# A change to a kernel

A Trainium2 kernel in raw Bass. Each change is traced through the code before it is run; then its result is given, and at the end why.

## The inputs

From the reference program:

~~~python
kernel_name = 'mk_xattn_seq_d4_seqx_r4_c09a52'
~~~

The reference program's inputs, by name, type and shape:

~~~text
x: float32 [8, 112, 256]
ctx_1024: float32 [8, 375, 256]
mask_Bx1xSxS2_ff0: float32 [8, 1, 112, 375]
L0_xattn_sa_ln_g: float32 [256]
L0_xattn_sa_ln_b: float32 [256]
L0_xattn_sa_in_w: float32 [768, 256]
L0_xattn_sa_in_b: float32 [768]
L0_xattn_sa_out_w: float32 [256, 256]
L0_xattn_sa_out_b: float32 [256]
L0_xattn_ca_q_ln_g: float32 [256]
L0_xattn_ca_q_ln_b: float32 [256]
L0_xattn_ca_kv_ln_g: float32 [256]
L0_xattn_ca_kv_ln_b: float32 [256]
L0_xattn_ca_in_w: float32 [768, 256]
L0_xattn_ca_in_b: float32 [768]
L0_xattn_ca_out_w: float32 [256, 256]
L0_xattn_ca_out_b: float32 [256]
L0_xattn_moe_ln_g: float32 [256]
L0_xattn_moe_ln_b: float32 [256]
L0_xattn_router_w: float32 [8, 256]
L0_xattn_router_b: float32 [8]
L0_xattn_e_fc1_w: float32 [8, 1024, 256]
L0_xattn_e_fc1_b: float32 [8, 1024]
L0_xattn_e_fc2_w: float32 [8, 256, 1024]
L0_xattn_e_fc2_b: float32 [8, 256]
L1_xattn_ln1a_g: float32 [256]
L1_xattn_ln1a_b: float32 [256]
L1_xattn_ln1b_g: float32 [256]
L1_xattn_ln1b_b: float32 [256]
L1_xattn_ln2a_g: float32 [256]
L1_xattn_ln2a_b: float32 [256]
L1_xattn_ln2b_g: float32 [256]
L1_xattn_ln2b_b: float32 [256]
L1_xattn_sa_qw: float32 [256, 256]
L1_xattn_sa_qb: float32 [256]
L1_xattn_sa_kw: float32 [256, 256]
L1_xattn_sa_kb: float32 [256]
L1_xattn_sa_vw: float32 [256, 256]
L1_xattn_sa_vb: float32 [256]
L1_xattn_sa_pw: float32 [256, 256]
L1_xattn_sa_pb: float32 [256]
L1_xattn_ca_qw: float32 [256, 256]
L1_xattn_ca_qb: float32 [256]
L1_xattn_ca_kw: float32 [256, 256]
L1_xattn_ca_kb: float32 [256]
L1_xattn_ca_vw: float32 [256, 256]
L1_xattn_ca_vb: float32 [256]
L1_xattn_ca_pw: float32 [256, 256]
L1_xattn_ca_pb: float32 [256]
L1_xattn_m1_w1: float32 [256, 1024]
L1_xattn_m1_b1: float32 [1024]
L1_xattn_m1_w2: float32 [1024, 256]
L1_xattn_m1_b2: float32 [256]
L1_xattn_m2_w1: float32 [256, 1024]
L1_xattn_m2_b1: float32 [1024]
L1_xattn_m2_w2: float32 [1024, 256]
L1_xattn_m2_b2: float32 [256]
L2_xattn_s1: float32 [256]
L2_xattn_wq_c: float32 [256, 16, 64]
L2_xattn_wk_c: float32 [256, 4, 64]
L2_xattn_wv_c: float32 [256, 4, 64]
L2_xattn_wo_c: float32 [1024, 256]
L2_xattn_s2: float32 [256]
L2_xattn_w1_1: float32 [256, 2048]
L2_xattn_w2_1: float32 [1024, 256]
L2_xattn_s3: float32 [256]
L2_xattn_wq_s: float32 [256, 16, 64]
L2_xattn_wk_s: float32 [256, 4, 64]
L2_xattn_wv_s: float32 [256, 4, 64]
L2_xattn_wo_s: float32 [1024, 256]
L2_xattn_s4: float32 [256]
L2_xattn_w1_2: float32 [256, 2048]
L2_xattn_w2_2: float32 [1024, 256]
L3_xattn_ln1_w: float32 [256]
L3_xattn_ln2_w: float32 [256]
L3_xattn_Wq: float32 [256, 1024]
L3_xattn_Wk: float32 [256, 256]
L3_xattn_Wv: float32 [256, 256]
L3_xattn_Wo: float32 [1024, 256]
L3_xattn_Wgate: float32 [256, 1024]
L3_xattn_Wup: float32 [256, 1024]
L3_xattn_Wdown: float32 [1024, 256]
~~~

## The kernel

This version passes the check below. Parts that the changes do not touch are left out, as marked.

~~~python
from contextlib import ExitStack
import numpy as np
import concourse.bass as bass
from concourse import mybir
F32 = mybir.dt.float32
I32 = mybir.dt.int32
F32R = mybir.dt.float32r
ALU = mybir.AluOpType
ACT = mybir.ActivationFunctionType
AX_X = mybir.AxisListType.X
P = 128
B, S, D = 8, 112, 256
T = 375
KC, KP = 3, 125
H, HG = 16, 4
DC = D // P
E, FF = 8, 1024
FC = FF // P
HALF = B // 2 * S
NEG = -1.0e30
SCHEDULES = {
    "L0_sa": dict(
        plan={1: ["XT"], 2: ["Q", "K0"], 3: ["V0"]},
        dve={0: ["norm"], 2: ["spread"], 3: ["stats"]},
# ... lines 25 to 44 stand in the diff
        dve={0: ["norm"], 3: ["ksq"], 4: ["kss"], 5: ["qsq"], 6: ["qss", "rsq"], 7: ["qsc", "ksc"]},
        pool={},
        out_step=3, lag=2, s_banks=4, t_banks=2, w_banks=[7, 5], out_bank=7),
    "L2_sa": dict(
        plan={0: ["XT", "QP0", "QP1"], 1: ["KP0", "V0"], 2: ["QT0", "QT1", "KT1"], 3: ["KT0"]},
        dve={0: ["norm"], 1: ["qsq", "qss", "ksq", "kss", "rsq", "qsc", "ksc"]},
        pool={},
        out_step=2, lag=1, s_banks=2, t_banks=2, w_banks=[7, 5, 2], out_bank=3),
    "L3_ca": dict(
        plan={1: ["XT"], 2: ["QP0"], 3: ["QP1"], 5: ["CT0"], 6: ["CT1"], 7: ["KP0"], 8: ["KP1"], 9: ["V0"],
# ... lines 55 to 57 left out
        out_step=6, lag=3, s_banks=2, t_banks=2, w_banks=[7, 3], out_bank=2),
}
class Attn:
    def __init__(self, name, dh, cross, kind, eps, norm_ctx=False, mask=None, qk=None, qkv_bias=False, out_bias=None,
                 reads_ctx=False):
        self.name, self.dh, self.cross, self.kind, self.eps = name, dh, cross, kind, eps
        self.norm_ctx, self.mask, self.qk, self.qkv_bias, self.out_bias = norm_ctx, mask, qk, qkv_bias, out_bias
        self.reads_ctx = reads_ctx
        self.nk = T if cross else S
        self.kp = KP if cross else S
        self.kc = KC if cross else 1
        self.cq = H * dh // P
        self.keys_first = qk == "norm"
        self.heads = 1 if cross and not self.keys_first else HG
        self.units = 4 * self.kc if self.keys_first else H // self.heads
# ... lines 73 to 79 stand in the diff
        self.s_banks, self.t_banks, self.w_banks, self.out_bank = (plan[x] for x in ("s_banks", "t_banks", "w_banks", "out_bank"))
        self.pieces = [x for s in sorted(self.plan) for x in self.plan[s]]
        self.bank_of = {x: i % len(self.w_banks) for i, x in enumerate(self.pieces)}
        self.early = [x for s in sorted(self.plan) if s < self.out_step for x in self.plan[s]]
    def in_bank(self, bank, before=None):
        end = len(self.pieces) if before is None else self.pieces.index(before)
# ... lines 86 to 107 left out
        self.i, self.o = i, o
    def __add__(self, k):
        return Batch(self.i, self.o + k)
def parity(m):
    return (m if isinstance(m, int) else m.o) % 2
# ... lines 113 to 119 stand in the diff
        if isinstance(blk, Attn):
            at["w"] += B * len(blk.pieces)
            for w in range(4):
                at[f"w{w}"] += B * blk.in_bank(w)
            at["out"] += B
# ... lines 125 to 132 stand in the diff
            at["o"] += B * blk.no
            at["qk"] += B * bool(blk.qk)
            at["ctx"] += B // 2 * (blk.cross or blk.reads_ctx)
            at["mask"] += B // 2 * (blk.mask == "input")
            at["wat"] += 1
# ... lines 138 to 148 left out
def columns():
    at, n = {}, 0
    def put(name, width):
        nonlocal n
        at[name] = n
        n += width
    for blk in BLOCKS:
# ... lines 156 to 158 left out
        if isinstance(blk, Attn):
            if blk.norm_ctx:
                put(blk.name + "_cg", DC)
                if blk.kind == "ln":
                    put(blk.name + "_cb", DC)
            if blk.qkv_bias:
                for x in "qkv":
                    put(blk.name + "_b" + x, DC)
        elif blk.act == "gelu" and blk.experts == 1:
# ... lines 168 to 173 stand in the diff
    put("sinq", 64)
    put("cosk", KC * 64)
    put("sink", KC * 64)
    put("earlier", E * E)
    put("rw", DC * E)
    return at, n
COL, NCOL = columns()
# ... lines 181 to 184 left out
def build(nc, x, ctx, mask, consts, rows, b2, rbias, attn_w, mlp_w, out):
    with ExitStack() as es:
        def sb(name, shape, dt=F32):
            return es.enter_context(nc.sbuf_tensor(name, shape, dt))
        def sem(name):
            return es.enter_context(nc.semaphore(name))
        X = sb("X", [S, B, D])
# ... lines 192 to 197 left out
        xn = sb("xn", [S, D])
        qs = sb("qs", [P, DC, S])
        wat = sb("wat", [P, 5 * FF])
        wml = sb("wml", [P, 8 * FF + 2 * FC])
        vz = sb("vz", [P, 2, KC * H * 32])
        stat = sb("stat", [KP, KC * B, 6])
        ctx_mean, ctx_var = sb("ctx_mean", [KP, KC * B])[:, :], sb("ctx_var", [KP, KC * B])[:, :]
        ctx_rstd = {kind: sb("ctx_rstd_" + kind, [KP, KC * B])[:, :] for kind in ("ln", "rms")}
        var = sb("var", [P, 32])
# ... lines 207 to 214 stand in the diff
                     cn=KC * D, hT=DC * S, cT=DC * T, qt=FF, kt=KC * D, sq=FF)
        arena = sb("arena", [P, sum(sizes.values())])
        view, a0 = {}, 0
        for k, n in sizes.items():
            view[k] = arena[:, a0:a0 + n]
            a0 += n
        qz = view["qz"].rearrange("p (t h s) -> p t h s", t=2, h=H)
# ... lines 222 to 227 stand in the diff
        hT = view["hT"].rearrange("p (c s) -> p c s", c=DC)
        cT = view["cT"].rearrange("p (c k) -> p c k", c=DC)
        qt, sq = view["qt"], view["sq"]
        kt = view["kt"].rearrange("p (k d) -> p k d", k=KC)
        G = arena[:, 0:FC * B * S].rearrange("p (f n) -> p f n", f=FC)
# ... lines 233 to 257 left out
        ones = sb("ones", [P, 64])
        ps = es.enter_context(nc.psum_tensor("ps", [P, 8, 512], F32))
        S_BANK, T_BANK, O_BANK, W_BANK = 0, 4, 6, 7
        L_BANK = 4
        cs = lambda name, n=1, p=P: cst[0:p, COL[name]:COL[name] + n]
        ident = cs("ident", P)
        loaded = sem("loaded")
        wat_loaded = [sem("wat_loaded0"), sem("wat_loaded1")]
        wml_loaded = [sem("wml_loaded0"), sem("wml_loaded1")]
        ctx_loaded = [sem("ctx_loaded0"), sem("ctx_loaded1")]
        mask_loaded = [sem("mask_loaded0"), sem("mask_loaded1")]
        stored = sem("stored")
        zeroed = sem("zeroed")
        w_full = sem("w_full")
        w_done = [sem(f"w_done{w}") for w in range(4)]
        out_full, out_done = sem("out_full"), sem("out_done")
        ctx_read = sem("ctx_read")
        xn_ready, cn_ready = sem("xn_ready"), sem("cn_ready")
        spread = sem("spread")
        qk_ready = sem("qk_ready")
        kr_ready = sem("kr_ready")
        rope_step = sem("rope_step")
        scored, masked, maxed = sem("scored"), sem("masked"), sem("maxed")
# ... lines 281 to 286 stand in the diff
        w_split, h_split = sem("w_split"), sem("h_split")
        taken = sem("taken")
        step = sem("step")
        f_full, f_act, f_done = sem("f_full"), sem("f_act"), sem("f_done")
        fu_read = sem("fu_read")
        h_full, h_done = sem("h_full"), sem("h_done")
        gate_full, gate_exp, gate_ready = sem("gate_full"), sem("gate_exp"), sem("gate_ready")
        gt_full, gt_done = sem("gt_full"), sem("gt_done")
        block = es.enter_context(nc.Block())
        PREV_CROSS = {}
        last = None
        for n, blk in enumerate(BLOCKS):
# ... lines 299 to 319 left out
        def mlp_weights(n, half=None):
# ... lines 321 to 323 left out
            w1 = wml[:, o:o + DC * w1n].rearrange("p (k n) -> p k n", k=DC)
            o += DC * w1n
            w2 = wml[:, o:o + FC * D].rearrange("p (f n) -> p f n", f=FC)
# ... lines 327 to 355 left out
        def count(base, per, b, k=0):
            if isinstance(b, int):
                return b * per + (base + k)
            return b.i * (2 * per) + max(b.o * per + base + k, 1)
        def more(b):
            return not isinstance(b, int) or b < B - 1
        def lagged(b, s, lag, units):
            b, s = (b, s - lag) if s >= lag else (b + -1, s - lag + units)
            return None if isinstance(b, int) and not 0 <= b < B else (b, s)
        def steps(b, blk, lag):
            return range(lag if isinstance(b, int) and b == B else blk.units)
        def evacuated(blk, st, m, name):
            w = blk.bank_of[name]
            return w_done[w], count(st[f"w{w}"], blk.in_bank(w), m, blk.in_bank(w, name) + 1)
        def wait_evacuated(eng, blk, st, m, names):
            for w in range(len(blk.w_banks)):
# ... lines 372 to 381 stand in the diff
            eng.wait_ge(s, value)
        @block.sync
        def _(sp):
            def load_attn(n):
                blk, o = BLOCKS[n], wat_at(n)
# ... lines 387 to 390 left out
                sp.dma_start(wat[:, o:o + attn_width(blk)], attn_w[n]).then_inc(wat_loaded[i % 2], 16)
            def load_mlp(n):
# ... lines 393 to 396 left out
                sp.dma_start(wml[:, WH * half:WH * half + mlp_width(blk)], mlp_w[n]).then_inc(wml_loaded[half], 16)
            def load_context(n):
# ... lines 399 to 408 left out
                for m in range(B):
# ... lines 410 to 413 left out
                    elif m >= 2:
                        if blk.norm_ctx:
                            sp.wait_ge(cn_ready, st["cn"] + m - 1)
                        else:
                            sp.wait_ge(w_full, st["w"] + (m - 2) * np_ + blk.pieces.index("CT1") + 1)
                        if blk.mask == "input":
                            sp.wait_ge(masked, st["masked"] + (m - 1) * blk.units)
# ... lines 421 to 424 left out
            sp.dma_start(bias_rows[:, :, :], rows.partition_broadcast(P)).then_inc(loaded, 16)
# ... lines 426 to 449 left out
        def _(pe):
            def attention(n):
                blk, st = BLOCKS[n], START[n]
                np_, units, gu, lag = len(blk.pieces), blk.units, blk.gu, blk.lag
                wq, wk, wv, wo = attn_weights(n)
                mm = nc.tensor.matmul
                def piece(m, name, outs_before):
                    par, half = parity(m), pair(m)
                    W_BANK = blk.w_banks[blk.bank_of[name]]
# ... lines 459 to 471 left out
                    elif name in ("CT0", "CT1"):
                        c = int(name[2])
                        if blk.norm_ctx:
                            pe.wait_ge(cn_ready, count(st["cn"], 1, m, 1))
                        else:
                            pe.wait_ge(ctx_loaded[par], half * 16 + (st["ctx"] * 16 + 16))
# ... lines 478 to 506 left out
                    elif name in ("QT0", "QT1"):
                        i = int(name[2])
                        if i == 0:
                            pe.wait_ge(qk_ready, count(st["qk"], 1, m, 1))
# ... lines 511 to 513 left out
                    elif name in ("KT0", "KT1"):
                        c = int(name[2])
                        if c == 0:
                            pe.wait_ge(*((kr_ready, count(0, 1, m, 1)) if blk.qk == "rope" else (qk_ready, count(st["qk"], 1, m, 1))))
                        for q in range(blk.kc):
                            last = nc.tensor.transpose(ps[:, W_BANK, q * blk.kp:(q + 1) * blk.kp],
                                                       kt[0:blk.kp, q, c * P:(c + 1) * P], ident[0:blk.kp, 0:blk.kp])
                    last.then_inc(w_full, 1)
# ... lines 522 to 530 stand in the diff
                        g, q = divmod(s, blk.kc)
                        mm(ps[0:blk.kp, S_BANK + s % blk.s_banks, 0:HG * S], kT[:, parity(b), g // 2, q * blk.kp:(q + 1) * blk.kp],
                           qz[:, parity(b), HG * g:HG * (g + 1)], start=True, stop=True).then_inc(scored, 1)
                        return
                    for i in range(blk.heads):
                        u = s * blk.heads + i
                        last = mm(ps[0:S, S_BANK + s % blk.s_banks, i * blk.nk:(i + 1) * blk.nk],
# ... lines 538 to 543 stand in the diff
                    buf = probs[0:S, s % blk.nprobs]
                    for i in range(blk.heads):
                        for q in range(blk.kc):
                            o = (i * blk.kc + q) * S
                            last = nc.tensor.transpose(ps[0:blk.kp, T_BANK + s % blk.t_banks, o:o + S],
                                                       buf[:, i * blk.nk + q * blk.kp:i * blk.nk + (q + 1) * blk.kp],
# ... lines 550 to 556 stand in the diff
                    else:
                        pe.wait_ge(exped, count(st["unit"], units, b, g + 1))
                    par = parity(b)
                    if g == blk.wg - 1:
                        wait(pe, o_done, count(st["o"], blk.no, b))
                        wait_evacuated(pe, blk, st, b, [x for x in blk.pieces if x[0] == "V"])
                    if g == 3 and blk.no == 2:
                        pe.wait_ge(o_done, count(st["o"], blk.no, b, 1))
                    kp = blk.kp
# ... lines 566 to 581 left out
                    last.then_inc(av_done, 1)
                def project(b, prep):
                    pe.wait_ge(o_done, count(st["o"], blk.no, b, blk.no))
                    if blk.out_bank in blk.w_banks:
                        k = sum(blk.bank_of[x] == 0 for x in blk.early) if more(prep + -1) else 0
                        wait(pe, w_done[0], count(st["w0"], blk.in_bank(0), prep, k))
# ... lines 588 to 590 left out
                pe.wait_ge(wat_loaded[st["wat"] % 2], 16 * (st["wat"] // 2 + 1))
                for k, name in enumerate(blk.pieces):
                    piece(0, name, None)
                    if k == 0:
                        wait(pe, out_done, st["out"])
                def body(b):
                    for s in steps(b, blk, blk.out_step + 1):
# ... lines 598 to 610 stand in the diff
                            for name in blk.plan.get(s, []):
                                piece(b + 1, name, count(st["out"], 1, b) if name not in blk.early else None)
                batches(pe, body)
            def feed_forward(n):
                blk, st = BLOCKS[n], START[n]
                mm = nc.tensor.matmul
                glu = blk.act != "gelu"
                def turn_tokens(b2_):
                    pe.wait_ge(xn_ready, st["xn"] + b2_ + 1)
                    if b2_ == B // 2 - 1:
                        wait(pe, out_done, st["out"])
# ... lines 622 to 628 left out
                if blk.experts > 1:
                    pe.wait_ge(h_done, st["hh"] + B // 2)
# ... lines 631 to 655 left out
                def expert(base_f, base_o, base_w, w2):
                    for f in range(FC):
                        pe.wait_ge(w_split, base_w + (f + 1))
                        for half in range(2):
                            t = 2 * f + half
                            if f == 0:
                                pe.wait_ge(h_split, st["hs"] + 2 * (half + 1))
# ... lines 663 to 669 left out
                            else:
                                wait(pe, f_done, base_f + (t - 1))
# ... lines 672 to 697 left out
        def _(act):
            go = nc.scalar.activation
            def attention(n):
                blk, st = BLOCKS[n], START[n]
                np_, units, lag, nk = len(blk.pieces), blk.units, blk.lag, blk.nk
                kp = blk.kp
                def piece(m, name):
                    par, k = parity(m), blk.pieces.index(name)
                    if name == "Q" and not blk.cross:
                        return
# ... lines 708 to 714 stand in the diff
                        for c in range(DC):
                            bias = cs(blk.name + "_b", DC)[:, c:c + 1] if blk.kind == "ln" else 0.0
                            last = go(hT[:, c], W[:, c * S:(c + 1) * S], ACT.Identity, bias=bias,
                                      scale=cs(blk.name + "_g", DC)[:, c:c + 1])
                    elif name in ("CT0", "CT1"):
                        c = int(name[2])
                        if blk.norm_ctx:
                            bias = cs(blk.name + "_cb", DC)[:, c:c + 1] if blk.kind == "ln" else 0.0
# ... lines 723 to 725 left out
                    elif name in ("K0", "K1"):
                        for i, c in enumerate([int(name[1])] if blk.cross else range(DC)):
                            last = go(kT[:, par, c, 0:nk], W[:, i * S:i * S + nk], ACT.Identity,
                                      bias=cs(blk.name + "_bk", DC)[:, c:c + 1])
# ... lines 730 to 755 left out
                def exps(b, s):
                    if blk.keys_first:
                        act.wait_ge(scored, count(st["unit"], units, b, s + 1))
                        g, q = divmod(s, blk.kc)
                        wait(act, av_done, count(st["group"], 2, b, g // 2 - 1))
# ... lines 761 to 774 stand in the diff
                        for c in range(DC):
                            last = go(oT[:, c], ps[:, O_BANK, c * S:(c + 1) * S], ACT.Identity,
                                      bias=cs(blk.name + "_bv", DC)[:, c:c + 1])
                    else:
                        last = go(oT[:, 4 * o:4 * o + 4], ps[:, O_BANK, 0:4 * S].rearrange("p (r s) -> p r s", s=S), ACT.Copy)
                    last.then_inc(o_done, 1)
                for name in blk.pieces:
                    piece(0, name)
                def body(b):
# ... lines 784 to 791 stand in the diff
                            elif blk.no == 2 and g % 2 == 1:
                                evacuate(at[0], g // 2)
                        if more(b):
                            for name in blk.plan.get(s, []):
                                piece(b + 1, name)
                batches(act, body)
            def feed_forward(n):
                blk, st = BLOCKS[n], START[n]
                def keep_tokens(b2_):
                    act.wait_ge(h_full, st["hh"] + b2_ + 1)
                    for c in range(DC):
                        bias = cs(blk.name + "_b", DC)[:, c:c + 1] if blk.kind == "ln" else 0.0
# ... lines 804 to 808 left out
                if blk.experts > 1:
                    act.wait_ge(gate_exp, 1)
                    go(lexp, rank, ACT.Exp).then_inc(gate_exp, 1)
# ... lines 812 to 815 left out
                def expert(base_f, base_o, b1):
                    for f in range(FC):
                        for half in range(2):
# ... lines 819 to 821 left out
                            if blk.act == "gelu":
                                if t == 0:
                                    act.wait_ge(out_full, base_o)
                                go(G[:, f, cols], ps[:, t % 4, 0:HALF], ACT.Gelu, bias=b1[:, f:f + 1]).then_inc(f_done, 1)
                            elif blk.act == "silu":
                                if t >= 2:
                                    act.wait_ge(f_done, base_f + (t - 1))
                                go(ta[:, t % 2], ps[:, 2 * (t % 2), 0:HALF], ACT.Silu).then_inc(f_act, 1)
                            else:
                                act.wait_ge(fu_read, base_f2 + (t + 1))
                                go(tb[:, t % 2], ta[:, t % 2], ACT.Sigmoid, scale=1.702).then_inc(f_act, 1)
# ... lines 833 to 848 left out
        def _(dve):
# ... lines 850 to 866 left out
            def context_statistics(link):
                k = KC * B
                me, mo, ve, vo = (stat[0:KP, :, j] for j in (1, 4, 2, 5))
                spread, t, a = ctx_var[:, :], newton[0:KP, 0:k], var[0:KP, 0:k]
# ... lines 871 to 905 left out
            def attention(n):
                blk, st = BLOCKS[n], START[n]
                np_, units, lag, nk, kp = len(blk.pieces), blk.units, blk.lag, blk.nk, blk.kp
                gu = blk.gu
# ... lines 910 to 912 left out
                def extra(name, m, link):
# ... lines 914 to 962 left out
                    elif name == "ksc":
                        k3 = kt[0:kp, 0:blk.kc].rearrange("p k (h d) -> p (k h) d", d=64)
                        v.tensor_tensor(k3, k3, rstd[0:kp, H:H + 4 * blk.kc].unsqueeze(2).broadcast_to([kp, 4 * blk.kc, 64]),
                                        ALU.mult).then_inc(qk_ready, 1)
                    elif name in ("kr0", "kr1", "kr2", "kr3"):
                        k4 = kt[0:KP].rearrange("p k (h d) -> p k h d", d=64)
                        s4 = sq[0:KP, 0:KC * D].rearrange("p (k h d) -> p k h d", k=KC, d=64)
                        for q in range(KC):
                            cos = cs("cosk", KC * 64, KP)[:, q * 64:(q + 1) * 64].unsqueeze(1)
                            sin = cs("sink", KC * 64, KP)[:, q * 64:(q + 1) * 64].unsqueeze(1)
                            if name == "kr0":
                                if q == 0:
                                    dve.wait_ge(*evacuated(blk, st, m, "KP1"))
# ... lines 976 to 985 left out
                def maxima(b, s):
                    par, half = parity(b), pair(b)
                    dve.wait_ge(scored, count(st["unit"], units, b, s + 1))
                    src = ps[0:S, S_BANK + s % blk.s_banks, 0:blk.heads * nk].rearrange("p (h k) -> p h k", k=nk)
                    if blk.mask:
                        wait(dve, exped, count(st["unit"], units, b, s - 1))
                        if blk.mask == "input":
                            if s == 0:
                                dve.wait_ge(mask_loaded[par], half * 16 + 16)
                            add = mask_sb[:, par].unsqueeze(1)
                        else:
                            add = cs("causal", S, S).unsqueeze(1).broadcast_to([S, HG, S])
                        dst = ms[0:S, s % 2, 0:blk.heads * nk].rearrange("p (h k) -> p h k", k=nk)
                        v.tensor_tensor(dst, src, add, ALU.add).then_inc(masked, 1)
# ... lines 1000 to 1009 stand in the diff
                    wait(dve, av_done, count(st["group"], 4 // blk.wg, b, g - 3 if blk.wg == 1 else g // 2 - 1))
                    T_ = ps[0:kp, T_BANK + s % blk.t_banks]
                    if blk.cross:
                        last = v.tensor_copy(pT[0:kp, g % 4, :, s % HG], T_[:, 0:KC * S].rearrange("p (k s) -> p k s", s=S))
                    else:
                        last = v.tensor_copy(pT[0:kp, g % 4, 0], T_[:, 0:HG * S].rearrange("p (h s) -> p h s", s=S))
                    last.then_inc(turned, 1)
                def add_chunks(b, s):
# ... lines 1018 to 1020 left out
                    dve.wait_ge(exped, count(st["unit"], units, b, s + 1))
# ... lines 1022 to 1025 left out
                    else:
                        dve.wait_ge(part_summed, count(0, 4, b, g + 1))
                        v.tensor_tensor(psums[0:kp, g], psums[0:kp, g], new, ALU.add).then_inc(summed, 1)
                def divide(b, p):
                    dve.wait_ge(av_done, count(st["group"], 2, b, p + 1))
                    v.reciprocal(inverse, ps[:, L_BANK, 0:HG * S]).then_inc(inverted, 1)
                    dve.wait_ge(inverted, count(st["pair"], 2, b, p + 1))
                    v.tensor_tensor(oT[:, 4 * p:4 * p + 4], ps[:, O_BANK, 0:HG * S].rearrange("p (r s) -> p r s", s=S),
                                    inverse.rearrange("p (r s) -> p r s", s=S), ALU.mult).then_inc(o_done, 1)
                def update(b):
                    dve.wait_ge(out_full, count(st["out"], 1, b, 1))
                    W = ps[0:S, blk.out_bank, 0:D]
                    if blk.out_bias is not None:
                        links[0](v.tensor_tensor(xo[:, 0], W, bias_rows[0:S, blk.out_bias], ALU.add))
                        v.tensor_tensor(xs(b), xo[:, 0], xs(b), ALU.add).then_inc(out_done, 1)
                    else:
                        v.tensor_tensor(xs(b), W, xs(b), ALU.add).then_inc(out_done, 1)
# ... lines 1043 to 1054 left out
                def body(b):
# ... lines 1056 to 1061 left out
                    links[0] = link
                    if blk.reads_ctx and b == B - 1:
                        dve.wait_ge(ctx_read, B)
                        context_statistics(context)
                        link = links[0] = Links(context.base + context.k)
# ... lines 1067 to 1081 stand in the diff
                            if b == B - 1 or b == B:
                                take_updated(b + -1)
                                tail = Links(links[0].base + links[0].k)
                                statistics(tail, n + 1, 0 if b == B - 1 else B - 1, b)
                                after[0] += tail.k
                        if more(b):
# ... lines 1088 to 1097 left out
            def feed_forward(n):
# ... lines 1099 to 1104 left out
                def split_tokens():
                    for b2_ in range(B // 2):
                        tokens = slice(2 * b2_ * S, (2 * b2_ + 2) * S)
                        dve.wait_ge(h_done, st["hh"] + b2_ + 1)
# ... lines 1109 to 1111 left out
                if blk.experts > 1:
# ... lines 1113 to 1117 left out
                    v.tensor_tensor(rank, logits, lmax.unsqueeze(2).broadcast_to([S, B, E]), ALU.subtract).then_inc(gate_exp, 1)
# ... lines 1119 to 1157 left out
                if blk.act != "gelu":
                    ba, bf = GLU_BASE[n]
                    for t in range(2 * FC):
                        f, half = t // 2, t % 2
                        cols = slice(half * HALF, (half + 1) * HALF)
                        dve.wait_ge(f_full, st["ff"] + t + 1)
                        g_ps, u_ps = ps[:, 2 * (t % 2), 0:HALF], ps[:, 2 * (t % 2) + 1, 0:HALF]
                        if blk.act == "swiglu":
# ... lines 1166 to 1170 left out
                            v.tensor_tensor(G[:, f, cols], tc[:, t % 2], tb[:, t % 2], ALU.mult).then_inc(f_done, 1)
                        else:
                            dve.wait_ge(f_act, ba + t + 1)
                            v.tensor_tensor(G[:, f, cols], u_ps, ta[:, t % 2], ALU.mult).then_inc(f_done, 1)
                for b in range(B):
                    dve.wait_ge(out_full, st["out"] + b + 1)
                    W = ps[0:S, T_BANK + b % 2, 0:D]
                    if blk.out_bias is not None:
                        link(v.tensor_tensor(xo[:, b % 2], W, bias_rows[0:S, blk.out_bias], ALU.add))
                        v.tensor_tensor(X[:, b], xo[:, b % 2], X[:, b], ALU.add).then_inc(out_done, 1)
                    else:
                        v.tensor_tensor(X[:, b], W, X[:, b], ALU.add).then_inc(out_done, 1)
# ... lines 1183 to 1198 left out
            for n, blk in enumerate(BLOCKS):
                wait(dve, out_done, START[n]["out"])
                (attention if isinstance(blk, Attn) else feed_forward)(n)
        @block.gpsimd
        def _(pool):
            pool.memset(ones[:, :], 1.0)
            pool.memset(vz[:, :, :], 0.0).then_inc(zeroed, 1)
            def attention(n):
                blk, st = BLOCKS[n], START[n]
# ... lines 1208 to 1215 stand in the diff
                    if k == 0:
                        pool.wait_ge(*evacuated(blk, st, m, "QP1"))
                    if k < 2:
                        d, o = slice(32 * k, 32 * k + 32), slice(32 - 32 * k, 64 - 32 * k)
                        ins = pool.tensor_tensor(sr3[:, :, d], q3[:, :, o], sin[:, :, d].broadcast_to([S, H, 32]), ALU.mult)
                    elif k < 4:
# ... lines 1222 to 1224 left out
                        ins = pool.tensor_tensor(q3[:, h], q3[:, h], cos.broadcast_to([S, 8, 64]), ALU.mult)
                    else:
# ... lines 1227 to 1229 left out
                        ins = pool.tensor_tensor(q3[:, h], q3[:, h], sr3[:, h], ALU.add)
                    if k < 4:
                        ins.then_inc(rope_step, 1)
                    elif k == 5:
                        ins.then_inc(qk_ready, 1)
# ... lines 1235 to 1251 stand in the diff
                width = 1 if BLOCKS[n].act == "gelu" else 2
                for f in range(FC):
                    hi, lo = chunk_parts(f, width)
                    w = w1.rearrange("p k (v n) -> p k v n", v=width)[:, :, :, f * P:(f + 1) * P]
                    wait(pool, f_full, base_f + (2 * f - 2))
                    one = ones[:, 0:1].unsqueeze(1).unsqueeze(1).broadcast_to([P, DC, width, P])
                    pool.tensor_tensor(hi, w, one, ALU.mult).then_inc(w_rounded, 1)
# ... lines 1259 to 1282 left out
def kernel(**inputs):
# ... lines 1284 to 1300 left out
    for blk, pre in (("L0_sa", "sa"), ("L0_ca", "ca")):
# ... lines 1302 to 1304 left out
    consts = np.zeros((P, NCOL), np.float32)
    def put(name, block_):
        consts[:block_.shape[0], COL[name]:COL[name] + block_.shape[1]] = block_
    for name, val in vec.items():
        put(name, pack_columns(val))
# ... lines 1310 to 1315 stand in the diff
    angle = np.arange(T, dtype=np.float32)[:, None] * inv_freq[None]
    cos = np.concatenate([np.cos(angle)] * 2, 1).astype(np.float32)
    sin = np.concatenate([-np.sin(angle), np.sin(angle)], 1).astype(np.float32)
    put("cosq", cos[:S])
    put("sinq", sin[:S])
    put("cosk", cos.reshape(KC, KP, 64).transpose(1, 0, 2).reshape(KP, -1))
    put("sink", sin.reshape(KC, KP, 64).transpose(1, 0, 2).reshape(KP, -1))
    put("earlier", np.tile((np.arange(E)[None] < np.arange(E)[:, None]).astype(np.float32).reshape(1, -1), (P, 1)))
    put("rw", chunked(np.ascontiguousarray(a[L0 + "router_w"].T)))
    arrays = {
        "x": a["x"], "ctx": a["ctx_1024"], "mask": a["mask_Bx1xSxS2_ff0"].reshape(B, S, T), "consts": consts,
        "rows": np.stack([a[L0 + "sa_out_b"], a[L0 + "ca_out_b"], a[L1 + "sa_pb"], a[L1 + "m1_b2"], a[L1 + "ca_pb"], a[L1 + "m2_b2"]]),
        "b2": a[L0 + "e_fc2_b"], "rbias": np.tile(a[L0 + "router_b"], B),
# ... lines 1329 to 1341 left out
    w1, w2, b1 = a[L0 + "e_fc1_w"], a[L0 + "e_fc2_w"], a[L0 + "e_fc1_b"]
# ... lines 1343 to 1357 left out
    got = run_bass_kernel_spmd(nc, [feeds], core_ids=[0])
    return got.results[0]["out_x"]
~~~

## The check

Each version is built for the chip and then run in the instruction-level simulator with its race detector on. The run must end, and the outputs must be finite and agree with the reference within bounds. A version can fail by a data race, a semaphore race, a deadlock, NaN or inf, wrong values, a read of memory that it has not written, or a refusal by the build. The simulator fills memory that was never written with NaN and refuses most reads of bytes that still belong to an earlier tile. The race detector takes semaphore waits and drains, with what follows from them, as order. Queue order serves between TensorE's matmuls and transposes, except in the row-tile case below; on another engine it does not order a compute instruction's write after an earlier compute instruction's read, whatever the distance. It also counts as data races, when nothing orders them, two engines on one PSUM bank and 32-partition quadrant, reads included; two matmuls from different row tiles of one tiling mode into one bank and quadrant; and two Pool instructions in which different Q7 cores both read or both write the same 16 partitions, the cores being counted from each operand's start partition. A wait on an engine's compute instruction covers its earlier compute instructions. Most reads of SBUF or PSUM bytes last written under another tensor's name are refused, padding included.

## Change 1, to the kernel above

~~~diff
--- before.py
+++ after.py
@@ -25,20 +25,20 @@
         pool={},
         out_step=3, lag=2, s_banks=2, t_banks=1, w_banks=[7, 2, 5], out_bank=3),
     "L0_ca": dict(
-        plan={2: ["XT"], 4: ["CT0"], 8: ["CT1"], 10: ["Q"], 12: ["K0"], 13: ["K1"], 14: ["V0"], 15: ["V1"]},
-        dve={0: ["norm"], 2: ["cnorm"]},
-        pool={12: ["spread0"], 14: ["spread1"]},
-        out_step=6, lag=3, s_banks=2, t_banks=2, w_banks=[7, 3, 2], out_bank=7),
+        plan={1: ["XT"], 2: ["CT0"], 3: ["CT1"], 5: ["Q"], 9: ["K0"], 10: ["K1"], 13: ["V0"], 14: ["V1"]},
+        dve={0: ["norm"], 1: ["cnorm"]},
+        pool={7: ["spread"]},
+        out_step=7, lag=4, s_banks=4, t_banks=2, w_banks=[7], out_bank=7),
     "L1_sa": dict(
         plan={1: ["XT"], 2: ["Q", "K0"], 3: ["V0"]},
         dve={0: ["norm"], 2: ["spread"]},
         pool={},
         out_step=3, lag=2, s_banks=2, t_banks=2, w_banks=[7, 2], out_bank=3),
     "L1_ca": dict(
-        plan={3: ["XT"], 5: ["CT0"], 6: ["CT1"], 9: ["Q"], 12: ["K0"], 13: ["K1"], 14: ["V0"], 15: ["V1"]},
+        plan={1: ["XT"], 2: ["CT0"], 3: ["CT1"], 5: ["Q"], 9: ["K0"], 10: ["K1"], 13: ["V0"], 14: ["V1"]},
         dve={0: ["norm"]},
-        pool={11: ["spread1"], 13: ["spread0"]},
-        out_step=6, lag=3, s_banks=2, t_banks=2, w_banks=[7, 3, 2], out_bank=7),
+        pool={7: ["spread"]},
+        out_step=7, lag=4, s_banks=4, t_banks=2, w_banks=[7], out_bank=7),
     "L2_ca": dict(
         plan={0: ["CT0", "CT1"], 1: ["XT", "KP0"], 2: ["KP1"], 3: ["QP0"], 4: ["QP1"], 5: ["V0"], 6: ["V1"],
               8: ["QT0"], 9: ["QT1", "KT1"], 10: ["KT0"]},
@@ -73,7 +73,8 @@
         self.gu = self.units // 4
         self.no = 1 if dh == 16 else 2
         self.wg = 1 if dh == 16 else 2
-        self.nprobs = 4
+        self.rows = cross and dh == 16
+        self.nprobs = 8 if self.rows else 4
         plan = SCHEDULES[name]
         self.plan, self.dve, self.pool = plan["plan"], plan["dve"], plan["pool"]
         self.out_step, self.lag = plan["out_step"], plan["lag"]
@@ -113,7 +114,7 @@
 def pair(m):
     return m // 2 if isinstance(m, int) else m.i + m.o // 2
 def starts():
-    at = dict(ws=0, hs=0, spread=0, w=0, w0=0, w1=0, w2=0, w3=0, turn=0, pair=0, out=0, xn=0, cn=0, unit=0, masked=0, group=0, o=0, qk=0, ctx=0, mask=0, ff=0, hh=0, wat=0, wml=0)
+    at = dict(ws=0, hs=0, spread=0, w=0, w0=0, w1=0, w2=0, w3=0, turn=0, row=0, pair=0, out=0, xn=0, cn=0, unit=0, masked=0, group=0, o=0, qk=0, ctx=0, mask=0, ff=0, hh=0, wat=0, wml=0)
     rows = []
     for blk in BLOCKS:
         rows.append(dict(at))
@@ -125,8 +126,9 @@
             at["xn"] += B
             at["cn"] += B * blk.norm_ctx
             at["unit"] += B * blk.units
-            at["turn"] += B * blk.units * (not blk.keys_first)
-            at["spread"] += B * 2 * (blk.dh == 16 and blk.cross)
+            at["turn"] += B * blk.units * (not blk.keys_first and not blk.rows)
+            at["row"] += B * blk.rows
+            at["spread"] += B * blk.rows
             at["pair"] += B * 2 * blk.keys_first
             at["masked"] += B * blk.units * bool(blk.mask)
             at["group"] += B * H // HG // blk.wg
@@ -168,6 +170,7 @@
             put(blk.name + "_b1", FC)
     put("mask16", 8)
     put("mask64", 2)
+    put("maskz", 2)
     put("ident", P)
     put("causal", S)
     put("cosq", 64)
@@ -207,8 +210,8 @@
         rstd = sb("rstd", [P, 32])
         newton = sb("newton", [P, 32])
         negmax = sb("negmax", [S, H])
-        rowsum = sb("rowsum", [S, H])
-        rinv = sb("rinv", [S, H])
+        rowsum = sb("rowsum", [S, 2, H])
+        rinv = sb("rinv", [S, 2, H])
         scratch = sb("scratch", [S, FF])
         xo = scratch[:, 2 * D:4 * D].rearrange("p (t d) -> p t d", t=2)
         sizes = dict(qz=2 * H * S, kT=2 * DC * T, pT=4 * KC * HG * S, probs=6 * 448, ms=2 * 448, oT=8 * S,
@@ -222,6 +225,10 @@
         kT = view["kT"].rearrange("p (t c k) -> p t c k", t=2, c=DC)
         pT = view["pT"].rearrange("p (t k h s) -> p t k h s", t=4, k=KC, h=HG)
         probs = view["probs"].rearrange("p (t k) -> p t k", t=6)
+        qzr = view["qz"][:, 0:8 * S].rearrange("p (t z c s) -> p t z c s", t=2, z=2, c=DC)
+        at_probs = sum(sizes[k] for k in ("qz", "kT", "pT"))
+        probs8 = arena[:, at_probs:at_probs + 8 * 448].rearrange("p (t k) -> p t k", t=8)
+        shares = view["sq"][:, 0:DC * S]
         ms = view["ms"].rearrange("p (t k) -> p t k", t=2)
         oT = view["oT"].rearrange("p (c s) -> p c s", s=S)
         cn = view["cn"].rearrange("p (k d) -> p k d", k=KC)
@@ -281,6 +288,9 @@
         exped, recipd, scaled = sem("exped"), sem("recipd"), sem("scaled")
         transposed, turned = sem("transposed"), sem("turned")
         av_done, o_done = sem("av_done"), sem("o_done")
+        row_maxed, row_inverted, row_turned = sem("row_maxed"), sem("row_inverted"), sem("row_turned")
+        row_kept, row_kept_act = sem("row_kept"), sem("row_kept_act")
+        shares_full, shares_kept, o_shared = sem("shares_full"), sem("shares_kept"), sem("o_shared")
         part_summed, summed = sem("part_summed"), sem("summed")
         inverted = sem("inverted")
         w_rounded = sem("w_rounded")
@@ -372,10 +382,8 @@
                 mine = [x for x in names if blk.bank_of[x] == w]
                 if mine:
                     eng.wait_ge(*evacuated(blk, st, m, max(mine, key=blk.pieces.index)))
-        def spread_q(ins, eng, blk, st, m, c):
-            eng.wait_ge(*evacuated(blk, st, m, "Q"))
-            ins.tensor_tensor(qz[:, parity(m), 8 * c:8 * c + 8], qs[:, c].unsqueeze(1).broadcast_to([P, 8, S]),
-                              cs("mask16", 8).unsqueeze(2).broadcast_to([P, 8, S]), ALU.mult).then_inc(spread, 1)
+        def kept_by_dve(s):
+            return 3 * (s // 4) + min(s % 4, 2) + 1
         def wait(eng, s, value):
             if isinstance(value, int) and value <= 0:
                 return
@@ -522,9 +530,11 @@
                 def scores(b, s):
                     free = masked if blk.mask else exped
                     base = st["masked"] if blk.mask else st["unit"]
+                    if blk.rows:
+                        if s % 4 == 0:
+                            scores_of_rows(b, s)
+                        return
                     wait(pe, free, count(base, units, b, s - blk.s_banks + 1))
-                    if s == 0 and blk.dh == 16 and blk.cross:
-                        pe.wait_ge(spread, count(st["spread"], 2, b, 2))
                     if s == 0:
                         wait_evacuated(pe, blk, st, b, [x for x in blk.pieces if x in ("Q", "Q0", "Q1", "K0", "K1", "QT0", "QT1", "KT0", "KT1")])
                     if blk.keys_first:
@@ -538,6 +548,33 @@
                                   qz[:, parity(b), head_of(u) if blk.dh == 16 else u],
                                   kT[:, parity(b), u // 8, 0:blk.nk], start=True, stop=True)
                     last.then_inc(scored, 1)
+                def scores_of_rows(b, s):
+                    wait(pe, exped, count(st["unit"], units, b, s))
+                    if s == 0:
+                        pe.wait_ge(spread, count(st["spread"], 1, b, 1))
+                        wait_evacuated(pe, blk, st, b, ["K0", "K1"])
+                    c, z = s // 8, s // 4 % 2
+                    for i in range(4):
+                        rows = slice(32 * i, 32 * i + 32)
+                        mm(ps[0:S, S_BANK + i, 0:blk.nk], qzr[rows, parity(b), z, c], kT[rows, parity(b), c, 0:blk.nk],
+                           start=True, stop=True).then_inc(scored, 1)
+                def turn_row(b, s):
+                    pe.wait_ge(exped, count(st["unit"], units, b, s + 1))
+                    if s % 4 == 1:
+                        wait(pe, row_kept_act, count(4 * st["row"], 4, b, (s - 2) // 4 + 1))
+                    else:
+                        wait(pe, row_kept, count(12 * st["row"], 12, b, kept_by_dve(s - 2)))
+                    for q in range(blk.kc):
+                        last = nc.tensor.transpose(ps[0:blk.kp, T_BANK + s % 2, q * S:(q + 1) * S],
+                                                   probs8[0:S, s % 8, q * blk.kp:(q + 1) * blk.kp], ident[0:S, 0:S])
+                    last.then_inc(row_turned, 1)
+                def share(b):
+                    pe.wait_ge(row_inverted, count(st["row"], 1, b, 1))
+                    for c in range(DC):
+                        last = nc.tensor.transpose(ps[:, O_BANK, (DC + c) * S:(DC + c + 1) * S],
+                                                   rinv[:, parity(b), 8 * c:8 * c + 8].unsqueeze(2).broadcast_to([S, 8, 16]),
+                                                   ident[0:S, 0:S])
+                    last.then_inc(shares_full, 1)
                 def turn(b, s):
                     pe.wait_ge(scaled, count(st["turn"], units, b, s + 1))
                     wait(pe, turned, count(st["turn"], units, b, s + 1 - blk.t_banks))
@@ -550,7 +587,10 @@
                                                        ident[0:S, 0:S])
                     last.then_inc(transposed, 1)
                 def weigh(b, g):
-                    if not blk.keys_first:
+                    if blk.rows:
+                        pe.wait_ge(row_kept, count(12 * st["row"], 12, b, 3 * (g + 1)))
+                        pe.wait_ge(row_kept_act, count(4 * st["row"], 4, b, g + 1))
+                    elif not blk.keys_first:
                         pe.wait_ge(turned, count(st["turn"], units, b, (g + 1) * gu))
                     elif blk.kc > 1:
                         pe.wait_ge(summed, count(0, 4, b, g + 1))
@@ -598,13 +638,17 @@
                         if b != B:
                             scores(b, s)
                         at = lagged(b, s, lag, units)
-                        if at and not blk.keys_first:
+                        if at and blk.rows:
+                            turn_row(*at)
+                        elif at and not blk.keys_first:
                             turn(*at)
                         at = lagged(b, s, lag + 1 - blk.keys_first, units)
                         if blk.keys_first and s == blk.out_step and b != 0:
                             project(b + -1, min(b + 1, B) if isinstance(b, int) else b + 1)
                         if at and at[1] % (gu * blk.wg) == gu * blk.wg - 1:
                             weigh(at[0], at[1] // gu)
+                            if blk.rows and at[1] == units - 1:
+                                share(at[0])
                         if not blk.keys_first and s == blk.out_step and b != 0:
                             project(b + -1, min(b + 1, B) if isinstance(b, int) else b + 1)
                         if more(b):
@@ -708,7 +752,7 @@
                     act.wait_ge(w_full, count(st["w"], np_, m, k + 1))
                     W = ps[:, blk.w_banks[blk.bank_of[name]]]
                     if name == "Q":
-                        wait(act, spread, count(st["spread"], 2, m))
+                        wait(act, spread, count(st["spread"], 1, m))
                         for c in range(DC):
                             last = go(qs[:, c], W[:, c * S:(c + 1) * S], ACT.Identity, bias=cs(blk.name + "_bq", DC)[:, c:c + 1])
                     elif name == "XT":
@@ -761,14 +805,28 @@
                         go(pT[0:kp, g, q], ps[0:kp, S_BANK + s % blk.s_banks, 0:HG * S].rearrange("p (h s) -> p h s", s=S), ACT.Exp)\
                             .then_inc(exped, 1)
                         return
+                    if blk.rows:
+                        act.wait_ge(row_maxed, count(8 * st["row"], 8, b, s // 2 + 1))
+                        wait(act, row_turned, count(16 * st["row"], 16, b, s - 7))
+                        go(probs8[0:S, s % 8, 0:nk], ps[0:S, S_BANK + s % 4, 0:nk], ACT.Exp, bias=negmax[:, s:s + 1],
+                           accum_out=rowsum[:, parity(b), s:s + 1]).then_inc(exped, 1)
+                        return
                     act.wait_ge(maxed, count(st["turn"], units, b, s + 1))
                     wait(act, transposed, count(st["turn"], units, b, s - blk.nprobs + 1))
                     src = ms[0:S, s % 2] if blk.mask else ps[0:S, S_BANK + s % blk.s_banks]
                     for i in range(blk.heads):
                         u = s * blk.heads + i
                         last = go(probs[0:S, s % blk.nprobs, i * nk:(i + 1) * nk], src[:, i * nk:(i + 1) * nk], ACT.Exp,
-                                  bias=negmax[:, u:u + 1], accum_out=rowsum[:, u:u + 1])
+                                  bias=negmax[:, u:u + 1], accum_out=rowsum[:, 0, u:u + 1])
                     last.then_inc(exped, 1)
+                def keep_row(b, s):
+                    act.wait_ge(row_turned, count(16 * st["row"], 16, b, s + 1))
+                    wait(act, av_done, count(st["group"], 4, b, s // 4 - 3))
+                    go(pT[0:kp, s // 4, :, s % 4], ps[0:kp, T_BANK + s % 2, 0:KC * S].rearrange("p (k s) -> p k s", s=S), ACT.Copy)\
+                        .then_inc(row_kept_act, 1)
+                def keep_shares(b):
+                    act.wait_ge(shares_full, count(st["row"], 1, b, 1))
+                    go(shares, ps[:, O_BANK, DC * S:2 * DC * S], ACT.Copy).then_inc(shares_kept, 1)
                 def evacuate(b, o):
                     act.wait_ge(av_done, count(st["group"], 4 // blk.wg, b, 4 if blk.no == 1 else o + 1))
                     if blk.dh == 16:
@@ -784,8 +842,14 @@
                     for s in steps(b, blk, lag + 1):
                         if b != B:
                             exps(b, s)
+                        at = lagged(b, s, lag, units)
+                        if at and blk.rows and at[1] % 4 == 3:
+                            keep_row(*at)
                         at = lagged(b, s, lag + 1, units)
-                        if at and not blk.keys_first and at[1] % blk.gu == blk.gu - 1:
+                        if at and blk.rows:
+                            if at[1] == units - 1:
+                                keep_shares(at[0])
+                        elif at and not blk.keys_first and at[1] % blk.gu == blk.gu - 1:
                             g = at[1] // blk.gu
                             if blk.no == 1 and g == 3:
                                 evacuate(at[0], 0)
@@ -1000,10 +1064,27 @@
                         dve.wait_ge(masked, count(st["masked"], units, b, s + 1))
                         src = dst
                     v.tensor_reduce(negmax[:, s * blk.heads:(s + 1) * blk.heads], src, AX_X, ALU.max, negate=True).then_inc(maxed, 1)
+                def maxima_of_rows(b, s):
+                    dve.wait_ge(scored, count(st["unit"], units, b, s + 2))
+                    v.tensor_reduce(negmax[:, s:s + 2], ps[0:S, S_BANK + s % 4:S_BANK + s % 4 + 2, 0:nk], AX_X, ALU.max, negate=True)\
+                        .then_inc(row_maxed, 1)
+                def invert_rows(b):
+                    dve.wait_ge(exped, count(st["unit"], units, b, units))
+                    v.reciprocal(rinv[:, parity(b)].rearrange("p (c i z) -> p c z i", c=DC, z=2),
+                                 rowsum[:, parity(b)].rearrange("p (c z i) -> p c z i", c=DC, z=2)).then_inc(row_inverted, 1)
+                def keep_row(b, s):
+                    dve.wait_ge(row_turned, count(16 * st["row"], 16, b, s + 1))
+                    wait(dve, av_done, count(st["group"], 4, b, s // 4 - 3))
+                    v.tensor_copy(pT[0:kp, s // 4, :, s % 4], ps[0:kp, T_BANK + s % 2, 0:KC * S].rearrange("p (k s) -> p k s", s=S))\
+                        .then_inc(row_kept, 1)
+                def share_out(b):
+                    dve.wait_ge(shares_kept, count(st["row"], 1, b, 1))
+                    v.tensor_tensor(oT[:, 0:DC].rearrange("p c s -> p (c s)"), ps[:, O_BANK, 0:DC * S], shares, ALU.mult)\
+                        .then_inc(o_shared, 1)
                 def reciprocals(b, s):
                     dve.wait_ge(exped, count(st["unit"], units, b, s + 1))
                     us = slice(s * blk.heads, (s + 1) * blk.heads)
-                    v.reciprocal(rinv[:, us], rowsum[:, us]).then_inc(recipd, 1)
+                    v.reciprocal(rinv[:, 0, us], rowsum[:, 0, us]).then_inc(recipd, 1)
                 def copy_turned(b, s):
                     dve.wait_ge(transposed, count(st["turn"], units, b, s + 1))
                     g = s // gu
@@ -1067,15 +1148,25 @@
                     for s in steps(b, blk, blk.out_step + 1):
                         if s == 0 and more(b) and blk.keys_first:
                             extra("norm", b + 1, link)
-                        if b != B and not blk.keys_first:
+                        if b != B and blk.rows:
+                            if s % 2 == 0:
+                                maxima_of_rows(b, s)
+                        elif b != B and not blk.keys_first:
                             maxima(b, s)
+                        if blk.rows and s == 0 and b != 0:
+                            invert_rows(b + -1)
                         at = lagged(b, s, 1, units)
-                        if at and not blk.keys_first:
+                        if at and not blk.keys_first and not blk.rows:
                             reciprocals(*at)
                         elif at and blk.kc > 1:
                             add_chunks(*at)
                         at = lagged(b, s, lag, units)
-                        if at and not blk.keys_first:
+                        if at and blk.rows:
+                            if at[1] % 4 != 3:
+                                keep_row(*at)
+                            elif at[1] == units - 1:
+                                share_out(at[0])
+                        elif at and not blk.keys_first:
                             copy_turned(*at)
                         if s == blk.out_step and b != 0:
                             update(b + -1)
@@ -1208,8 +1299,12 @@
                 units, nk = blk.units, blk.nk
                 q3 = qt[0:S].rearrange("p (h d) -> p h d", d=64)
                 def prepare(name, m):
-                    if name[:6] == "spread":
-                        return spread_q(pool, pool, blk, st, m, int(name[6]))
+                    if name == "spread":
+                        pool.wait_ge(*evacuated(blk, st, m, "Q"))
+                        pool.tensor_tensor(qzr[:, parity(m)].rearrange("p z c s -> p z (c s)"),
+                                           qs[:, :].rearrange("p c s -> p (c s)").unsqueeze(1).broadcast_to([P, 2, DC * S]),
+                                           cs("maskz", 2).unsqueeze(2).broadcast_to([P, 2, DC * S]), ALU.mult).then_inc(spread, 1)
+                        return
                     k = int(name[2])
                     cos = cs("cosq", 64, S).unsqueeze(1)
                     sin = cs("sinq", 64, S).unsqueeze(1)
@@ -1235,17 +1330,24 @@
                 def scale(b, s):
                     pool.wait_ge(recipd, count(st["turn"], units, b, s + 1))
                     p3 = probs[0:S, s % blk.nprobs, 0:blk.heads * nk].rearrange("p (h k) -> p h k", k=nk)
-                    r3 = rinv[:, s * blk.heads:(s + 1) * blk.heads].unsqueeze(2).broadcast_to([S, blk.heads, nk])
+                    r3 = rinv[:, 0, s * blk.heads:(s + 1) * blk.heads].unsqueeze(2).broadcast_to([S, blk.heads, nk])
                     pool.tensor_tensor(p3, p3, r3, ALU.mult).then_inc(scaled, 1)
+                def add_value_bias(b):
+                    pool.wait_ge(o_shared, count(st["row"], 1, b, 1))
+                    pool.tensor_tensor(oT[:, 0:DC], oT[:, 0:DC], cs(blk.name + "_bv", DC).unsqueeze(2).broadcast_to([P, DC, S]), ALU.add)\
+                        .then_inc(o_done, 1)
                 order = [x for s in sorted(blk.pool) for x in blk.pool[s]]
                 for name in order:
                     prepare(name, 0)
                 def body(b):
+                    if blk.rows and b != 0:
+                        add_value_bias(b + -1)
                     for s in steps(b, blk, 0):
                         if more(b):
                             for name in blk.pool.get(s, []):
                                 prepare(name, b + 1)
-                        scale(b, s)
+                        if not blk.rows:
+                            scale(b, s)
                 if not blk.keys_first:
                     batches(pool, body)
             def split_weights(n, w1, base_f, base_w):
@@ -1310,6 +1412,7 @@
     rows16 = np.arange(P)[:, None]
     put("mask16", (rows16 // 16 == np.arange(8)[None]).astype(np.float32) * np.float32(0.25))
     put("mask64", (rows16 // 64 == np.arange(2)[None]).astype(np.float32) * np.float32(0.125))
+    put("maskz", (rows16 // 16 % 2 == np.arange(2)[None]).astype(np.float32) * np.float32(0.25))
     put("ident", np.eye(P, dtype=np.float32))
     put("causal", np.triu(np.full((S, S), NEG, np.float32), 1))
     inv_freq = (1.0 / np.float32(10000.0) ** (np.arange(0, 64, 2, dtype=np.float32) / np.float32(64))).astype(np.float32)
~~~

### Trace

1. The hunks, in order.
- Schedules: `L0_ca` and `L1_ca` get new piece steps, `pool={7: ["spread"]}`, `out_step=7, lag=4, s_banks=4`, `w_banks=[7]`.
- `Attn`: `rows` is true for cross blocks with dh 16; `nprobs` is 8 there.
- `starts()`: `row` is new; `turn` and `spread` are recounted.
- Columns: `maskz`.
- Buffers: `rowsum` and `rinv` become [S, 2, H]; the views `qzr`, `probs8` (over probs and ms) and `shares` (over sq) are new.
- Semaphores: `row_maxed`, `row_inverted`, `row_turned`, `row_kept`, `row_kept_act`, `shares_full`, `shares_kept`, `o_shared`.
- `kept_by_dve` replaces `spread_q`.
- PE: `scores_of_rows` (banks 0-3), `turn_row` (banks 4, 5), `share` (bank 6, columns 224-447), new waits in `weigh`, new loop branches.
- ACT: row exps, `keep_row`, `keep_shares`, loop branches.
- DVE: `maxima_of_rows`, `invert_rows`, `keep_row`, `share_out`, loop branches.
- Pool: a single spread, `add_value_bias`, and `scale` skipped for rows.
- Host: the `maskz` values.

2. Views. `qzr` takes 2·2·2·S = 8·S columns of qz. `probs8` takes 8·448, exactly probs (6·448) plus ms (2·448), which follow each other in `sizes`. `shares` takes 224 of sq's 1024 columns. All are slices of `arena`, so the tensor name does not change. The additions to `rowsum` and `rinv` come to 32 fp32, 128 bytes per partition.

3. Do the head indices agree? For unit s, c = s//8, z = s//4%2 and i = s%4. Partitions 32i..32i+31 hold heads 8c+2i and 8c+2i+1, and `maskz` keeps the half whose `rows16 // 16 % 2` equals z, so the head is 8c+2i+z. `invert_rows` reads rowsum as (c z i) and writes rinv as (c i z), the same map. The body of `head_of` is left out, so its agreement cannot be read here.

4. Do the four row tiles meet in one bank? Tile i writes `S_BANK + i`, so each has its own bank. The next group waits on `exped` for all s earlier units, and DVE's maxima come before those exps through `row_maxed`. DVE reading banks 2 and 3 while ACT reads 0 and 1 touches different banks. No collision there.

5. T banks. `turn_row` at s=0 waits kept_by_dve(-2) = -3+2+1 = 0, the whole previous batch. At s=1 it waits row_kept_act with (-1)//4+1 = 0, again the previous batch. s=2 gives 1, s=3 gives 2, s=4 gives kept(2) = 3, s=5 gives ACT count 1, s=6 gives kept(4) = 4. Each names the keeper of s-2, the last reader of that bank. Per batch there are 12 DVE and 4 ACT increments, matching the bases `12 * st["row"]` and `4 * st["row"]`.

6. Is a `probs8` slot rewritten too soon? `exps` waits row_turned for s-7, which is the completion of turn s-8. That closes the reuse. Before `L1_ca`, the slots over ms were read by ACT in `L1_sa`; DVE waits on `exped` there before it produces `row_maxed`, which ACT then waits on.

7. `rowsum` and `rinv` parity. ACT writes rowsum for b+2 after a `row_maxed` of b+2, which DVE issues after `invert_rows(b)` (body b+1, s=0). `rinv` of batch b was last read by `share(b-2)`, and DVE waited on `shares_kept` for it beforehand. Ordered, provided the share chain itself advances.

8. The share chain, with lag=4 and units=16, in body b=1 for batch 0.
- PE: `at = lagged(b, s, lag + 1 - blk.keys_first, units)` has lag 5. at[1] = s-5+16 = 15 gives s=4, so `weigh(0, 3)` and `share(0)` fall in step 4, after scores_of_rows(1, 4).
- ACT: `at = lagged(b, s, lag + 1, units)`, at[1] = 15, is also s=4: `keep_shares(0)` in step 4.
- DVE: `at = lagged(b, s, lag, units)` has lag 4. at[1] = s-4+16 = 15 gives s=3, so `share_out(0)` runs in step 3.

So DVE demands the shares one step before ACT makes them. Does anything on ACT before `keep_shares` need a later DVE instruction?

9. ACT's step begins with `if b != B: exps(b, s)`, ahead of both `keep_row` and `keep_shares`. At b=1, s=4 that exp does `act.wait_ge(row_maxed, count(8 * st["row"], 8, b, s // 2 + 1))`. For L0_ca, with st["row"] = 0, this is 8+3 = 11.
DVE's row_maxed increments are eight in body 0, then one at (1, 0), giving 9, and one at (1, 2), giving 10. The eleventh comes from `maxima_of_rows(1, 4)` in step 4.
Before that, in step 3, DVE reaches `dve.wait_ge(shares_kept, count(st["row"], 1, b, 1))`, which is shares_kept >= 1. The only increment is `.then_inc(shares_kept, 1)` in `keep_shares(0)`, behind the blocked exp.

10. Could another path release either one? `shares_kept` is raised nowhere else and `row_maxed` only in `maxima_of_rows`. Each engine queue here is in order; the Trainium skill's PSUM page calls the ScalarE and VectorE queues strict FIFO, so ACT cannot run `keep_shares` past the exp and DVE cannot run the maxima past `share_out`.
PE is not the missing party: scores_of_rows(1, 4) needs exped at `st["unit"]` plus 16+4 = 20, supplied by exps(1, 3), whose row_maxed need is 8+2 = 10 and is met. `share(0)` needs row_inverted 1, from DVE step 0. PE can thus set `shares_full`, with ACT never reaching its wait on it.
If the loop is traced with a `Batch`, the order inside the body is the same and the cycle remains.

11. Does execution get that far? In body 0, lagged returns None for s < lag, so no share work occurs. PE step 4 needs exped at `st["unit"]` plus 4 from ACT step 3; PE step 8 needs exped at `st["unit"]` plus 8 from ACT step 7; `weigh(0, 0)` at step 8 needs row_kept 3 (DVE step 6) and row_kept_act 1 (ACT step 7). PE step 5's turn_row(0, 1), in body 1 form, needs ACT's keep of s=15 at step 3. All these are met. Pool's spread(1) at step 7 follows Q(1), evacuated at step 5.

12. Remaining places. `add_value_bias` touches only SBUF, legal for Pool, and `body(B)` still reaches it because it stands before the loop. oT is rewritten after update(b-1) has waited on `out_full`. The stride-zero `rinv` operand of `share` is a three-dimensional stationary access; the Trainium skill does not say it is refused, and a source may repeat elements. Bank 6 passes from PE to ACT to DVE through `shares_full`, `shares_kept` and `o_done`.

13. Weighing. The DVE–ACT cycle in steps 8 to 10 is certain on every schedule: DVE holds at shares_kept >= 1 and ACT at row_maxed >= 11, early in the second batch of L0_ca. No certain race or refusal was found ahead of it; the left-out `head_of` and the three-dimensional transpose operand remain smaller doubts. The forecast is a deadlock.

Verdict before the run: it deadlocks (chance of passing: 3 in 100).

### Result

The version was refused by the build.

~~~text
AssertionError: matmul: the stationary operand (lhsT) lowers to [[32, 112], [1, 8], [0, 16]], which must be a [K, M] pattern with exactly one free dimension (got 3 dims including the partition dim); slice or rearrange lhsT so its free dims merge (the compiler back end: "RHS AP can only have one free dimension")
  line 657, in attention: batches(pe, body)
  line 362, in batches: body(Batch(i, 1))
  line 651, in body: share(at[0])
  line 574, in share: last = nc.tensor.transpose(ps[:, O_BANK, (DC + c) * S:(DC + c + 1) * S],
~~~

## Trying a fix

The message refuses the first operand of `nc.tensor.transpose` in `share`. Change 1's `rinv[:, parity(b), 8 * c:8 * c + 8].unsqueeze(2).broadcast_to([S, 8, 16])` lowers to 112 partitions, then [1, 8] and [0, 16]: two free dimensions, which cannot merge, since one step is 0. A stationary operand may have one. The 16-fold repetition must therefore be stored before PE reads it. DVE's reciprocal can write it, if ACT files each row sum at 8c+2i+z. Columns 224 to 479 of `oT` are idle in these blocks; one buffer suffices, as `invert_rows` follows the previous batch's `shares_kept`. Steps 8 to 10 also hold: DVE awaits shares in step 3, while ACT's `keep_shares` stands behind an exp needing DVE's step 4. `share_out` can move to `lag + 1`, looked up separately for `body(B)`.

~~~diff
--- before.py
+++ after.py
@@ -230,4 +230,5 @@
         probs8 = arena[:, at_probs:at_probs + 8 * 448].rearrange("p (t k) -> p t k", t=8)
         shares = view["sq"][:, 0:DC * S]
+        wide = view["oT"][0:S, DC * S:DC * S + H * 16]
         ms = view["ms"].rearrange("p (t k) -> p t k", t=2)
         oT = view["oT"].rearrange("p (c s) -> p c s", s=S)
@@ -573,5 +574,5 @@
                     for c in range(DC):
                         last = nc.tensor.transpose(ps[:, O_BANK, (DC + c) * S:(DC + c + 1) * S],
-                                                   rinv[:, parity(b), 8 * c:8 * c + 8].unsqueeze(2).broadcast_to([S, 8, 16]),
+                                                   wide[:, c * P:(c + 1) * P],
                                                    ident[0:S, 0:S])
                     last.then_inc(shares_full, 1)
@@ -809,6 +810,7 @@
                         act.wait_ge(row_maxed, count(8 * st["row"], 8, b, s // 2 + 1))
                         wait(act, row_turned, count(16 * st["row"], 16, b, s - 7))
+                        place = 8 * (s // 8) + 2 * (s % 4) + s // 4 % 2
                         go(probs8[0:S, s % 8, 0:nk], ps[0:S, S_BANK + s % 4, 0:nk], ACT.Exp, bias=negmax[:, s:s + 1],
-                           accum_out=rowsum[:, parity(b), s:s + 1]).then_inc(exped, 1)
+                           accum_out=rowsum[:, parity(b), place:place + 1]).then_inc(exped, 1)
                         return
                     act.wait_ge(maxed, count(st["turn"], units, b, s + 1))
@@ -1071,6 +1073,6 @@
                 def invert_rows(b):
                     dve.wait_ge(exped, count(st["unit"], units, b, units))
-                    v.reciprocal(rinv[:, parity(b)].rearrange("p (c i z) -> p c z i", c=DC, z=2),
-                                 rowsum[:, parity(b)].rearrange("p (c z i) -> p c z i", c=DC, z=2)).then_inc(row_inverted, 1)
+                    v.reciprocal(wide.rearrange("p (h r) -> p h r", r=16),
+                                 rowsum[:, parity(b)].unsqueeze(2).broadcast_to([S, H, 16])).then_inc(row_inverted, 1)
                 def keep_row(b, s):
                     dve.wait_ge(row_turned, count(16 * st["row"], 16, b, s + 1))
@@ -1165,8 +1167,9 @@
                             if at[1] % 4 != 3:
                                 keep_row(*at)
-                            elif at[1] == units - 1:
-                                share_out(at[0])
                         elif at and not blk.keys_first:
                             copy_turned(*at)
+                        ended = lagged(b, s, lag + 1, units)
+                        if ended and blk.rows and ended[1] == units - 1:
+                            share_out(ended[0])
                         if s == blk.out_step and b != 0:
                             update(b + -1)
~~~

Each share transpose now reads 128 adjacent columns, one free dimension. In step 4 DVE issues `maxima_of_rows` first, so ACT's exp can run and `keep_shares` follows, before DVE waits in `share_out`. The last batch is reached at step 4 of `body(B)`. No allocation or semaphore count grows. Remaining risks are the repeated input of the reciprocal, the order of heads in the left-out part of `weigh`, and races in lines that the build had not reached. Chance of passing: 77 in 100.

The patched version was refused by the build.

~~~text
IndexError: index 4 for dimension 1 is out of range [0, 4) for [128, 4, 3, 4, 112]. Note bass does not support negative indexing.
  line 1191, in attention: batches(dve, body)
  line 361, in batches: body(0)
  line 1164, in body: add_chunks(*at)
  line 1105, in add_chunks: new = pT[0:kp, g, q].rearrange("p h s -> p (h s)")
~~~

### A second try, on top of the first

The stationary operand is accepted now: the build passed PE and ACT and stopped in DVE's `body(0)`. The first fault is gone, and one it hid shows, also from change 1. The patch had missed this branch. `rows` is true in the cross blocks with dh 16, so `if at and not blk.keys_first and not blk.rows` fails there, and the untouched `elif at and blk.kc > 1` takes them, since kc is 3. Before the change, `not blk.keys_first` caught them. `add_chunks` serves the `keys_first` blocks alone: their scores give g and q as `divmod(s, blk.kc)`. With 16 units, s = 13 gives 13 // 3 = 4, outside the four slots of `pT`, `[128, 4, 3, 4, 112]`. The branch must name `blk.keys_first`. The other changed branches test `rows` first.

~~~diff
--- before.py
+++ after.py
@@ -1161,5 +1161,5 @@
                         if at and not blk.keys_first and not blk.rows:
                             reciprocals(*at)
-                        elif at and blk.kc > 1:
+                        elif at and blk.keys_first and blk.kc > 1:
                             add_chunks(*at)
                         at = lagged(b, s, lag, units)
~~~

Row blocks now skip both `reciprocals` and `add_chunks`, so no index of 4 arises and no stray `summed` increment or `part_summed` wait remains. Blocks with `keys_first` take the same calls as before the change. The moved `share_out` and the reordered sums have still not run; the head order inside the left-out lines, the broadcast reciprocal and undetected races between engines remain the risks, while space and counts stay as they were. Chance of passing: 77 in 100.

The patched version passed the check.

The run confirms the one-free-dimension operand, the `add_chunks` guard and the final order together in the simulator; the patched version was not run on a chip. It cures both build faults. The move of `share_out` was never tested alone, so the cycle stays a reading of the code. The patch gives up the placing of `share_out` one step earlier and the two buffers for the inverted sums: DVE's reciprocal now writes 256 stored elements per partition into one buffer, in place of a 16-element result that PE was to broadcast. The second half of `rinv` no longer serves the row blocks and could be taken back.

## Why change 1 failed

The rule that decides the case comes from the build's message: a stationary operand is a [K, M] pattern with one free dimension. The two free dimensions here could merge only if the outer step equalled the inner step times the inner count, and 0·16 is 0, against the outer step of 1. Before the change `rinv` went only to elementwise instructions on DVE and Pool, and the printed transposes took slices that merge.

The second fault is a matter of branches. In an `if`/`elif` chain, narrowing the first condition hands the excluded cases to the next one, so its condition has to turn away those it was not written for.

The trace in hindsight. Step 12 went wrong. It met the operand and let it pass because a source may repeat elements; that is a statement about a DMA's source, not about a TensorE stationary operand. Step 13 then ranked the operand as a smaller doubt behind the deadlock, although a refusal by the build comes before any run. The kernel's printed transposes, such as the one on `kt[0:blk.kp, q, c * P:(c + 1) * P]`, take slices with a single free dimension, and writing out the pairs of steps and counts shows the difference.

The cycle of steps 8 to 10 recounts correctly, but no run showed it, as no program with it was built. The patched version lacks it, since `lagged(b, s, lag + 1, units)` moves `share_out` to step 4, behind that step's maxima.

No step visited `elif at and blk.kc > 1:`, which the row blocks had come to enter. This was a second refusal by the build, so step 11's "All these are met" and step 13's finding of no certain refusal were both drawn without it. Step 11's `turn_row(0, 1)` should read (1, 1).

To carry over. When a change feeds a broadcast or rearranged view to a TensorE transpose or matmul, write out its step and count pairs and check that the stationary operand's free dimensions merge into one, before tracing any semaphore. When it narrows an `if`, follow the excluded cases into the `elif` below.
